# A change to a kernel

A Trainium2 kernel in Tile. Each change is traced through the code before it is run; then its result is given, and at the end why.

## The inputs

From the reference program:

~~~python
kernel_name = 'mk_xattn_ffn_d1_seqx_r4_fa3e8d'
~~~

The reference program's inputs, by name, type and shape:

~~~text
x: float32 [8, 256, 512]
fside_S2_0: float32 [256]
ctx_2048: float32 [8, 256, 512]
L0_xattn_k: float32 [32, 512]
L0_ffn_gate_w: float32 [8, 512]
L0_ffn_shared_wg: float32 [704, 512]
L0_ffn_shared_wu: float32 [704, 512]
L0_ffn_shared_wd: float32 [512, 704]
L0_ffn_exp_wg: float32 [8, 352, 512]
L0_ffn_exp_wu: float32 [8, 352, 512]
L0_ffn_exp_wd: float32 [8, 512, 352]
~~~

## The kernel

This version passes the check below. Parts that the changes do not touch are left out, as marked.

~~~python
from contextlib import ExitStack
import concourse.bass as bass
import concourse.tile as tile
from concourse import mybir
from concourse.masks import make_identity
from concourse._compat import with_exitstack
F32 = mybir.dt.float32
I32 = mybir.dt.int32
AF = mybir.ActivationFunctionType
ALU = mybir.AluOpType
AX = mybir.AxisListType
PE = mybir.EngineType.PE
P = 128
B, D, L = 8, 256, 512
NH = 8
H = D // NH
NT = 16
R = D // NT
NTOK = NT * P
NLB = L // P
NCHUNK = 4
TPC = NT // NCHUNK
TC = TPC * P
NEXP = 8
FF = 352
F_TILES = [(0, 128), (128, 128), (256, 96)]
SFF = 2 * FF
NSF = 6
LAST = SFF % P
SEVEN = 3
HT = TC // 2
NGU = 2 * NLB * FF
NWD = len(F_TILES) * L
Q = 32
NQ = P // Q
HALVES = 2 * NTOK // P
CPE = NTOK // P
SQUARES = (7, 8, 9, 11, 12, 13, 14)
NPURE, NMIX, NCOND = 26, NEXP, 16
NSURE, NHALF = NPURE + NMIX, NMIX + NCOND
NBLK = NPURE + NHALF
HP = P // 2
SIN, SOUT = (0, 0, 1, 1), (0, 1, 1, 0)
BIN, BOUT = (1, 3, 0, 2), (0, 2, 1, 3)
STRAIGHT, TURNED = (6, 7, 4, 5, 3, 2, 5, 4), (2, 3)
TZ = [(d, d - 1) for d in STRAIGHT] + [(d - 1, d) for d in TURNED] + [(1, 0), (0, 1)]
NTZ = len(TZ) * HP
TZ_AT = {(0, 3): 0, (1, 3): 2, (0, 1): 4, (1, 2): 4, (0, 2): 6, (2, 3): 8}
TZ_10, TZ_01 = 10, 11
H9 = 10
EPS = 1e-5
CTXBUFS, TZBUFS = 5, 3
WARM, FILL = 5, 3
SCALE = 2.5
# ... lines 55 to 69 left out
):
    nc = tc.nc
    V, G, A, T, S = nc.vector, nc.gpsimd, nc.scalar, nc.tensor, nc.sync
    ctx.enter_context(tc.manual_schedule())
    PS = bass.MemoryType.PSUM
    def pool(name, bufs=1, stack=ctx, **kw):
        return stack.enter_context(tc.tile_pool(name=name, bufs=bufs, **kw))
# ... lines 77 to 80 left out
    rows = pool("rows", 4)
    shp = pool("shp", stack=shared_scope)
    cvp = pool("cvp", 3, stack=conv_scope, side="right")
    ps_acc = pool("ps_acc", 3, stack=ps_scope, space=PS)
    ps_tp = pool("ps_tp", 2, stack=ps_scope, space=PS)
    x1, x2, ctxT, tzs = {}, {}, {}, {}
    def load_tile(t):
        if t < NT:
            x1[t] = cvp.tile([P, L], F32, tag="x1", name=f"x1_{t}")
            S.dma_start(out=x1[t], in_=xv[t])
            ctxT[t] = cvp.tile([P, NLB + 2, B, R], F32, tag="ctx", name=f"ctxT_{t}", bufs=CTXBUFS)
            S.dma_start(out=ctxT[t], in_=cT[t])
    def load_residual(t):
        if 0 <= t < NT:
            x2[t] = shp.tile([P, L], F32, tag="x2", name=f"x2_{t}", bufs=9)
            S.dma_start(out=x2[t], in_=x[t])
    def load_toeplitz(h):
        if h < H:
            tzs[h] = cvp.tile([P, NTZ], F32, tag="tz", name=f"tz_{h}", bufs=TZBUFS)
            S.dma_start(out=tzs[h], in_=toep[h])
# ... lines 101 to 104 left out
    ones = const.tile([P, P], F32, name="ones")
    G.memset(ones, 1.0)
    A.activation(const.tile([P, 1], F32, name="table_first"), ones[:, :1], AF.Sqrt)
    filler = rows.tile([P, 2 * P], F32, tag="xg", name="filler")
    G.memset(filler, 0.0)
    ident = const.tile([P, P], F32, name="ident")
    make_identity(nc, ident)
    skip_sb = const.tile([P, D], F32, name="skip_sb")
    S.dma_start(out=skip_sb, in_=skip.partition_broadcast(P))
    gw_sb = const.tile([P, NLB, 32], F32, name="gw_sb")
    G.memset(gw_sb, 0.0)
    S.dma_start(out=gw_sb[:, :, :NEXP], in_=gwT.rearrange("(k p) e -> p k e", p=P))
    load_tile(2)
    rank = const.tile([P, NEXP], F32, name="rank")
    base = const.tile([P, NEXP], F32, name="base")
# ... lines 120 to 122 left out
    upper = const.tile([P, P], F32, name="upper")
# ... lines 124 to 133 left out
    def iota(name, n, step, mult, base=0, dtype=F32):
        t = const.tile([P, n], dtype, name=name)
        G.iota(
            t,
            pattern=[[step, n]],
            base=base,
            channel_multiplier=mult,
            allow_small_or_imprecise_dtypes=True,
        )
        return t
    tokoff = iota("tokoff", NT, P, 1, base=-NTOK)
    lane = iota("lane", 1, 0, 1)
    place = const.tile([P, NEXP], F32, name="place")
    G.tensor_copy(place, base)
    xn_d = dram.tile([NTOK + P, L], F32, name="xn_d")
    xv_d = [dram.tile([P, L], F32, name=f"xv_d{t}") for t in range(NT)]
    cv_d = {t: dram.tile([P, L], F32, name=f"cv_d{t}") for t in SQUARES}
    NCOL = NEXP * CPE
    table = dram.tile([P * NCOL, 2], F32, name="table")
    zero = rows.tile([P, L], F32, tag="xg", name="zero")
    G.memset(zero, 0.0)
    S.dma_start(out=table.rearrange("(p c) f -> p (c f)", p=P), in_=zero[:, : 2 * NCOL])
    S.dma_start(out=xn_d[NTOK:, :], in_=zero)
    S.dma_start(out=out[NTOK:, :], in_=zero)
    entries = const.tile([P, NCHUNK, TPC, 2, 2], F32, name="entries")
    masks = []
    for n in range(2):
# ... lines 161 to 163 left out
        masks.append(const.tile([P, 2 * TPC + 1, NEXP], F32, name=f"mask{n}"))
        G.memset(masks[n], 0.0)
    wshd = shp.tile([P, NSF, L], F32, name="wshd")
    wst_d = [dram.tile([P, 14 * P], F32, name=f"wst_d{ft}") for ft in range(NSF - 1)]
    raw, ups = {}, {}
    def raw_load(ft):
        tag, n = ("hT", NSF * TC) if ft % 2 == 0 else ("tb", 4 * TC)
        whole = shp.tile([P, n], F32, tag=tag, name=f"raw_{ft}")
        raw[ft] = whole[:, : 14 * P]
        S.dma_start(out=raw[ft][:, : 8 * P], in_=sgu[:, ft * 8 * P : (ft + 1) * 8 * P])
    def raw_sums(ft):
        def q(n):
            return raw[ft][:, n * 2 * P : (n + 1) * 2 * P]
        G.tensor_tensor(q(4), q(2), q(3), ALU.add)
        G.tensor_tensor(q(2), q(0), q(2), ALU.subtract)
        G.tensor_tensor(q(5), q(4), q(0), ALU.subtract)
        G.tensor_tensor(q(6), q(1), q(5), ALU.subtract)
    def raw_store(ft):
        S.dma_start(out=wst_d[ft], in_=raw.pop(ft))
    def load_up(n):
        if n >= NCHUNK * NSF:
            return
        c, ft = divmod(n, NSF)
        w = ups[n] = shp.tile([P, 14, P], F32, tag="wst", name=f"wst_{c}_{ft}", bufs=2)
        flat = w.rearrange("p n m -> p (n m)")
        if ft == NSF - 1 or c >= SEVEN:
            m = (8 if ft < NSF - 1 else 4) * P
            A.dma_start(out=flat[:, :m], in_=sgu[:, ft * 8 * P : ft * 8 * P + m])
        else:
            A.dma_start(out=flat, in_=wst_d[ft])
    def load_shared():
        S.dma_start(
            out=wshd[:, : NSF - 1], in_=sd[: (NSF - 1) * P].rearrange("(t p) d -> p t d", p=P)
        )
        for half in range(2):
            S.dma_start(
                out=wshd[half * LAST : (half + 1) * LAST, NSF - 1], in_=sd[(NSF - 1) * P :]
            )
    def stats(mv, n, src):
        st = small.tile([P, V.BN_STATS_DIM], F32, tag="st", name=f"st{n}")
        V.bn_stats(st, src)
        V.bn_aggr(mv, st)
    eps = const.tile([P, 1], F32, name="eps")
    G.memset(eps, EPS)
    def root(n, var, scale):
        r = small.tile([P, 1], F32, tag="rstd", name=f"rstd{n}", bufs=3)
        A.activation(r, var, AF.Sqrt, scale=scale, bias=eps)
        return r
    def sums_of(src, scratch, n):
        mean = small.tile([P, 1], F32, tag="mean", name=f"mean{n}")
        var = small.tile([P, 1], F32, tag="var", name=f"var{n}")
        A.activation(scratch, src, AF.Identity, accum_out=mean)
        A.mul(mean, mean, -1.0 / L)
        A.activation(scratch, src, AF.Square, bias=mean, accum_out=var)
        return mean, var
    def bias_of(n, mean, r):
        nb = small.tile([P, 1], F32, tag="nb", name=f"nb{n}", bufs=3)
        A.mul(nb, mean, r)
        return r, nb
    def rstd_of(mv, n):
        r = root(n, mv[:, 1:2], 1.0)
        V.reciprocal(r, r)
        nb = small.tile([P, 1], F32, tag="nb", name=f"nb{n}", bufs=3)
        V.scalar_tensor_tensor(nb, mv[:, 0:1], -1.0, r, ALU.mult, ALU.mult)
        return r, nb
    def normed(xn, src, rb):
        A.activation(xn, src, AF.Identity, scale=rb[0], bias=rb[1])
    def transposed(dst, src, n):
        pt = ps_tp.tile([P, NLB, P], F32, tag="tp", name=f"pt{n}")
        for k in range(NLB):
            T.transpose(pt[:, k, :], src[:, k * P : (k + 1) * P], ident)
        A.copy(dst, pt)
    vT, convT, xfT, xn1, xn2 = {}, {}, {}, {}, {}
    def make_first_vT():
        vT[0] = cvp.tile([P, NLB, B, R], F32, tag="vT", name="vT_0")
        xn = xn1.pop(0)
        pt = ps_tp.tile([P, NLB, P], F32, tag="tp", name="ptv_0")
        for mb in range(NLB):
            k = BIN.index(mb)
            T.transpose(pt[:, k, :], xn[:, k * P : (k + 1) * P], ident)
        first = BIN.index(0)
        for at in slice(first, first + 1), slice(0, first), slice(first + 1, NLB):
            A.copy(vT[0][:, at].rearrange("p k b r -> p k (b r)"), pt[:, at])
    def make_vT(t):
        vT[t] = cvp.tile([P, NLB, B, R], F32, tag="vT", name=f"vT_{t}")
        transposed(vT[t].rearrange("p k b r -> p k (b r)"), xn1.pop(t), f"v_{t}")
    xq = {}
    def quarters(key, rows_d):
        xq[key] = cvp.tile([P, NQ, P], F32, tag="xq", name=f"xq_{key[0]}{key[1]}", bufs=3)
        for q in range(NQ):
            S.dma_start(
                out=xq[key][q * Q : (q + 1) * Q],
                in_=rows_d[:, q * P : (q + 1) * P].rearrange("(c b) m -> b c m", b=Q),
            )
    def squares_T(dst, key):
        V.transpose(
            dst.rearrange("p k (c b) -> p c k b", b=Q),
            xq.pop(key).rearrange("p c (k a) -> p c k a", a=Q),
        )
    ahead = {}
    def first_sums(t):
        if t >= NT:
            return
        xn1[t] = cvp.tile([P, NQ, NLB, Q], F32, tag="xn1", name=f"xn1_{t}", bufs=2)
        ahead[t] = sums_of(x1[t], xn1[t].rearrange("p s k a -> p (s k a)"), f"1_{t}")
    def first_root(t):
        mean, var = ahead[t]
        ahead[t] = mean, root(f"1_{t}", var, 1.0 / L)
    def first_norm(t):
        mean, r = ahead.pop(t)
        V.reciprocal(r, r)
        rb = bias_of(f"1_{t}", mean, r)
        xn = xn1.pop(t)
        normed(xn, x1.pop(t).rearrange("p (k s a) -> p s k a", s=NQ, a=Q), rb)
        A.dma_start(out=xv_d[t], in_=xn.rearrange("p s k a -> p (s k a)"))
    def square_vT(t):
        vT[t] = cvp.tile([P, NLB, B, R], F32, tag="vT", name=f"vT_{t}")
        squares_T(vT[t].rearrange("p k b r -> p k (b r)"), ("v", t))
    def second_norm(t, rb):
        xn = cvp.tile([P, L], F32, tag="xn2", name=f"xn2_{t}", bufs=2)
        normed(xn, x2[t], rb)
        A.dma_start(out=xn_d[t * P : (t + 1) * P, :], in_=xn)
        if t < NT - 1:
            return
        xn2[t] = cvp.tile([P, NLB, NQ, Q], F32, tag="xn1", name="xn2_kqa", bufs=2)
        A.copy(xn2[t], xn.rearrange("p (q k a) -> p k q a", q=NQ, a=Q))
    def xfT_of(t):
        c, i = divmod(t, TPC)
        if i == 0:
            xfT[c] = shp.tile([P, NLB, TPC, P], F32, tag="xfT", name=f"xfT_{c}", bufs=2)
        return xfT[c][:, :, i, :]
    def square_xfT(t):
        squares_T(xfT_of(t), ("f", t))
    def make_xfT(t):
        transposed(xfT_of(t), xn2.pop(t).rearrange("p k q a -> p (k q a)"), f"f_{t}")
    kvs, kss, boths = {}, {}, {}
    def head_cols(h):
        t, hh = divmod(h, 2)
        return t, slice(hh * NH, (hh + 1) * NH)
    def make_kv(h):
# ... lines 304 to 306 left out
        kv = cvp.tile([P, NLB, B, NH, NH], F32, tag="kv", name=f"kv_{h}")
        for mb in range(NLB):
            at = BIN.index(mb)
            G.tensor_tensor(
                kv[:, at],
                vT[t][:, at, :, cols].unsqueeze(2).to_broadcast([P, B, NH, NH]),
                ctxT[t][:, at, :, cols].unsqueeze(3).to_broadcast([P, B, NH, NH]),
                ALU.mult,
            )
        kvs[h] = kv
        if h >= H9:
            ks = rows.tile([P, L], F32, tag="xg", name=f"ks_{h}")
            flat = kv.rearrange("p k b j i -> p k (b j i)")
            G.tensor_tensor(ks, flat[:, BIN.index(0)], flat[:, BIN.index(1)], ALU.add)
            td = cvp.tile([P, 2, P], F32, tag="td", name=f"td_{h}", bufs=2)
            tb = tzs[h][:, : 4 * P].rearrange("p (n m q) -> p n m q", n=2, m=2)
            G.tensor_tensor(td, tb[:, :, 0], tb[:, :, 1], ALU.subtract)
            kss[h] = ks, td
    def conv_products(h):
        kv, tz = kvs.pop(h).rearrange("p k b j i -> p k (b j i)"), tzs.pop(h)
        nine = h >= H9
        if nine:
            ks, td = kss.pop(h)
            same = ps_acc.tile([P, 2, L], F32, tag="acc", name=f"same_{h}")[:, 0]
        pss = {
            n: ps_acc.tile([P, 2, B, NH, NH], F32, tag="acc", name=f"cv_{h}_{n}")
# ... lines 333 to 335 left out
        banks = [pss[n // 2][:, n % 2].rearrange("p b j i -> p (b j i)") for n in places]
# ... lines 337 to 341 left out
        def product(lb, w, x, cols=whole):
            here = [n for n in range(2) if cols.start <= n * HP < cols.stop]
            first = left[lb][here[0]] == total[lb][here[0]]
            for n in here:
                left[lb][n] -= 1
            return T.matmul(
                banks[lb][cols],
                lhsT=w,
                rhs=x,
                start=first,
                stop=all(left[lb][n] == 0 for n in here),
            )
        def of(at, n=2, rows=whole):
            return tz[rows, at * HP : (at + n) * HP]
        def diagonal():
            def corner(lb, same_in, same_out):
                n = SIN[lb] if same_in else 1 - SIN[lb]
                at = TZ_01 if (n == 0) == (same_in == same_out) else TZ_10
                cols = half[SOUT[lb] if same_out else 1 - SOUT[lb]]
                return product(lb, of(at, 1, half[n]), kv[half[n], BIN.index(lb)], cols)
# ... lines 362 to 365 left out
            tc.add_manual_dep(
# ... lines 367 to 377 left out
        else:
            order = [(0, 1), (2, 3)]
            T.matmul(same, lhsT=of(TZ_AT[0, 2]), rhs=ks, start=True, stop=True)
            again, turned = [
                rows.tile([P, L], F32, tag="xg", name=f"{name}_{h}") for name in ("same", "turned")
# ... lines 383 to 387 left out
        for pair in order:
# ... lines 389 to 398 left out
    def weigh(h, n, ps):
        t, cols = head_cols(h)
        if t not in convT:
            convT[t] = cvp.tile([P, NLB, B, R], F32, tag="conv", name=f"convT_{t}", bufs=2)
# ... lines 403 to 406 left out
        prod = cvp.tile([P, 2 * B, NH, NH], F32, tag="prod", name=f"prod_{h}_{n}", bufs=1)
# ... lines 408 to 421 left out
    BY_HEAD = "p k b (h i) -> p (k b h) i"
    def skip_products(h):
        if h >= H:
            return
        t, cols = head_cols(h)
        if t not in skips:
            skips[t] = cvp.tile([P, NLB, B, R], F32, tag="skip", name=f"skip_{t}")
        G.tensor_tensor(
            skips[t].rearrange("p k b r -> p (k b) r")[:, :, cols],
            kvs[h].rearrange("p k b j i -> p (k b) (j i)")[:, :, :: NH + 1],
            skip_sb[:, h * NH : (h + 1) * NH].unsqueeze(1).to_broadcast([P, NLB * B, NH]),
            ALU.mult,
        )
    def skip_sum(t):
        if t >= NT:
            return
        n = 2 * B * 2
        sums[t] = small.tile([P, 3 * n], F32, tag="w", name=f"w_{t}")
        V.tensor_reduce(
            sums[t][:, : 2 * n], skips[t].rearrange(BY_HEAD, i=NH), AX.X, ALU.add
        )
    def skip_turn(t):
        if t >= NT:
            return
        n = 2 * B * 2
        for half in range(2):
            A.copy(
                sums[t][half * HP : (half + 1) * HP, 2 * n :],
                sums[t][(1 - half) * HP : (2 - half) * HP, :n],
            )
    def skip_spread(t):
        if t >= NT:
            return
        G.tensor_tensor(
            skips[t].rearrange(BY_HEAD, i=NH),
            ctxT[t][:, 2:].rearrange(BY_HEAD, i=NH),
            sums.pop(t)[:, 2 * B * 2 :].unsqueeze(2).to_broadcast([P, NLB * B * 2, NH]),
            ALU.mult,
        )
    def add_skip(t):
        V.tensor_tensor(convT[t], convT[t], skips.pop(t), ALU.add)
    res = {}
    def residual_T(t):
        pt = ps_tp.tile([P, NLB, P], F32, tag="tp", name=f"ptr_{t}")
        for k in range(NLB):
            T.transpose(pt[:, k, :], convT[t][:, k].rearrange("p b r -> p (b r)"), ident)
        res[t] = pt
    def residual_squares(t):
        rt = rows.tile([P, NQ, NLB, Q], F32, tag="xT", name=f"rt_{t}", bufs=3)
# ... lines 471 to 474 left out
        S.dma_start(out=cv_d[t], in_=rt.rearrange("p j k a -> p (j k a)"))
        rd = rows.tile([P, NQ, NLB, Q], F32, tag="xT", name=f"rd_{t}", bufs=3)
# ... lines 477 to 482 left out
    def add_residual(t):
        if t not in SQUARES:
            add_residual_T(t)
            return
        V.tensor_tensor(x2[t], x2[t], res.pop(t), ALU.add)
    def add_residual_T(t):
        ps = res.pop(t).rearrange("p k (i a) -> p k i a", a=Q)
        v = x2[t].rearrange("p (i k a) -> p k i a", i=NQ, a=Q)
        V.tensor_tensor(v, v, ps, ALU.add)
    lg, plT, picks = {}, {}, {}
    scatters = []
    def route_logits(c):
        pl = ps_tp.tile([P, TC], F32, tag="tp", name=f"pl_{c}")
        for k in range(NLB):
            T.matmul(
                pl[32 * k : 32 * (k + 1)],
                lhsT=gw_sb[:, k, :],
                rhs=xfT[c][:, k].rearrange("p i t -> p (i t)"),
                start=True,
                stop=True,
            )
        lg[c] = small.tile([P, TC], F32, tag="lg", name=f"lg_{c}")
        A.copy(lg[c], pl)
    def route_T(c):
        plT[c] = ps_tp.tile([P, TPC, P], F32, tag="tp", name=f"plT_{c}")
        for i in range(TPC):
            T.transpose(plT[c][:, i, :], lg[c][:, i * P : (i + 1) * P], ident)
    shape = [P, TPC, NEXP]
    def along(t):
        return t.unsqueeze(2).to_broadcast(shape)
    def route_scores(c):
        logit = small.tile(shape, F32, tag="logit", name=f"logit_{c}")
        V.tensor_reduce(
            logit,
            plT[c].rearrange("p i (k e) -> p i e k", k=NLB)[:, :, :NEXP, :],
            AX.X,
            ALU.add,
        )
        A.activation(plT[c][:, :, :NEXP], logit, AF.Sigmoid)
    def route_pick(c):
        def rt(name, s=shape, dtype=F32):
            return small.tile(s, dtype, tag=name, name=f"{name}_{c}")
        ps = plT.pop(c)
        def pt(n, m=NEXP):
            return ps[:, :, 32 * n : 32 * n + m]
# ... lines 528 to 530 left out
        for n in range(2):
            src = left if n else score
            top.append(rt(f"top{n}", [P, TPC]))
            sel.append(rt(f"sel{n}"))
            V.tensor_reduce(top[n], src, AX.X, ALU.max)
            V.tensor_tensor(key, src, along(top[n]), ALU.is_equal)
            V.tensor_tensor(key, key, rank.unsqueeze(1).to_broadcast(shape), ALU.mult)
            V.tensor_reduce(best, key, AX.X, ALU.max)
            V.tensor_tensor(sel[n], key, along(best), ALU.is_equal)
            if n == 0:
                V.scalar_tensor_tensor(left, sel[0], -2.0, score, ALU.mult, ALU.add)
        second, den = pt(3, 1)[:, :, 0], ps[:, :, 3 * 32 + 1]
        V.tensor_reduce(second, left, AX.X, ALU.max)
        V.tensor_tensor(den, top[0], second, ALU.add)
        V.tensor_scalar(den, den, 1e-20, 1.0 / SCALE, ALU.add, ALU.mult)
        V.reciprocal(den, den)
        entry = entries[:, c]
        for n in range(2):
            V.tensor_tensor(entry[:, :, n, 1], top[n], den, ALU.mult)
        mask = masks[c % 2]
        V.tensor_tensor(key, key, along(best), ALU.is_equal)
# ... lines 552 to 554 left out
    def route_ranks(c):
        _, _, mask = picks[c]
        ps = ps_tp.tile([P, TPC + 1, NEXP], F32, tag="tp", name=f"rk_{c}")
        for n in range(TPC + 1):
            T.matmul(
                ps.rearrange("p i e -> p (i e)"),
                lhsT=ones if n else upper,
                rhs=mask[:, TPC - n : 2 * TPC + 1 - n].rearrange("p i e -> p (i e)"),
                start=(n == 0),
                stop=(n == TPC),
            )
        ranks[c] = ps
    def route_places(c):
        def rt(name, s=shape, dtype=F32):
            return small.tile(s, dtype, tag=name, name=f"{name}_{c}")
        sel, entry, _ = picks.pop(c)
        ps = ranks.pop(c)
        pos = ps[:, :TPC]
        V.tensor_tensor(pos, pos, place.unsqueeze(1).to_broadcast(shape), ALU.add)
        V.tensor_tensor(place, place, ps[:, TPC], ALU.add)
        for n in range(2):
            at, to = rt("at"), rt(f"to{n}", [P, TPC], I32)
            V.tensor_tensor(at, pos, sel[n], ALU.mult)
            with nc.allow_low_precision(reason="whole numbers below 2**14"):
                V.tensor_reduce(to, at, AX.X, ALU.add)
            for i in range(TPC):
                ins = G.indirect_dma_start(
                    out=table,
                    out_offset=bass.IndirectOffsetOnAxis(ap=to[:, i : i + 1], axis=0),
                    in_=entry[:, i, n, :],
                    in_offset=None,
                    bounds_check=P * NCOL - 1,
                    oob_is_err=True,
                )
                tc.declare_no_dep(ins.ins, group="table", reason="no two rows have one place")
                tc.add_to_no_dep_group("table", ins.ins)
                scatters.append(ins)
    hTs, tbs = {}, {}
    owed, owed_last = [], []
    def token_sums(c, engine):
        tb = tbs[c] = shp.tile([P, 4, 2, HT], F32, tag="tb", name=f"tb_{c}")
        b11, b12, b21, b22 = [
            xfT[c][:, k : k + 2].rearrange("p k i t -> p k (i t)")[:, :, n : n + HT]
            for k in (0, 2)
            for n in (0, HT)
        ]
        t1, t2, t3, t4 = [tb[:, n] for n in range(4)]
        engine.tensor_tensor(t1, b12, b11, ALU.subtract)
        engine.tensor_tensor(t2, b22, t1, ALU.subtract)
        engine.tensor_tensor(t4, b21, t2, ALU.subtract)
        engine.tensor_tensor(t3, b22, b12, ALU.subtract)
    def seven_step(c, ft):
        n = c * NSF + ft
        load_up(n + 1)
        w = ups.pop(n)
        if ft == 0:
            hTs[c] = shp.tile([P, NSF, TC], F32, tag="hT", name=f"hT_{c}")
        pair = ps_acc.tile([P, 2, TC], F32, tag="acc", name=f"gu_{c}_{ft}")
        first, second = slice(0, HT), slice(HT, TC)
        p11, p12, p21, p22 = [pair[:, n, at] for n in range(2) for at in (first, second)]
        g = shp.tile([P, TC], F32, tag="g", name=f"g_{c}_{ft}", bufs=2)
        u = hTs[c][:, ft, :]
        def rhs(k, at):
            return xfT[c][:, k : k + 2].rearrange("p k i t -> p k (i t)")[:, :, at]
        tb = tbs[c]
        for n, (ps, a, b, copy) in enumerate((
            (p22, 0, rhs(0, first), g[:, first]),
            (p12, 4, tb[:, 0], u[:, second]),
            (p11, 1, rhs(2, first), None),
            (p22, 5, tb[:, 1], g[:, second]),
            (p21, 3, tb[:, 3], None),
            (p12, 6, rhs(2, second), None),
            (p22, 2, tb[:, 2], u[:, first]),
        )):
            for k in range(2):
                T.matmul(
                    ps,
                    lhsT=w[:, 2 * a + k],
                    rhs=b[:, k],
                    start=n < 2 and k == 0,
                    stop=k == 1,
                    skip_group_check=True,
                )
            if copy is not None:
                A.copy(copy, ps)
        def rest():
            V.tensor_tensor(g, g, pair[:, 0], ALU.add)
            sg = shp.tile([P, TC], F32, tag="sg", name=f"sg_{c}_{ft}", bufs=1)
            A.activation(sg, g, AF.Sigmoid)
            V.tensor_tensor(u, u, pair[:, 1], ALU.add)
            G.tensor_tensor(sg, sg, g, ALU.mult)
            owed_last.append(lambda: V.tensor_tensor(u, u, sg, ALU.mult))
        owed.append(rest)
    def up_step(c, ft):
        if c < SEVEN and ft < NSF - 1:
            seven_step(c, ft)
            return
        n = c * NSF + ft
        load_up(n + 1)
        w7 = ups.pop(n)
        if ft == 0:
            hTs[c] = shp.tile([P, NSF, TC], F32, tag="hT", name=f"hT_{c}")
        rhs = [xfT[c][:, k].rearrange("p i t -> p (i t)") for k in range(NLB)]
        pair = ps_acc.tile([P, 2, TC], F32, tag="acc", name=f"gu_{c}_{ft}")
        def product(n):
            ps = pair[:, n]
            for k in range(NLB):
                T.matmul(
                    ps, lhsT=w7[:, n * NLB + k], rhs=rhs[k], start=(k == 0), stop=(k == NLB - 1)
                )
            return ps
        if ft < NSF - 1:
            w = P
            g, u = product(0), product(1)
        else:
            w = LAST
            g = product(0)
            u = g[w:]
        sg = shp.tile([P, TC], F32, tag="g", name=f"sg_{c}_{ft}", bufs=2)
        A.activation(sg[:w], g[:w], AF.Sigmoid)
        def rest():
            V.tensor_tensor(sg[:w], sg[:w], g[:w], ALU.mult)
            if ft < NSF - 1:
                V.tensor_tensor(hTs[c][:, ft, :], sg, u, ALU.mult)
                return
            for half in range(2):
                V.tensor_tensor(
                    by_half(hTs[c][half * w : (half + 1) * w, ft], half),
                    by_half(sg[:w], half),
                    by_half(u, half),
                    ALU.mult,
                )
        owed.append(rest)
    def by_half(a, half):
        return a.rearrange("p (i h t) -> p i h t", h=2, t=P)[:, :, half]
    pair, both = [], []
    def down_step(c, i):
        settle()
        finish()
        t = c * TPC + i
        if i % 2 == 0:
            both.append(ps_acc.tile([P, 2, L], F32, tag="acc", name=f"dn_{t}"))
        ps = both[-1][:, i % 2]
        for ft in range(NSF - 1):
            T.matmul(
                ps,
                lhsT=hTs[c][:, ft, i * P : (i + 1) * P],
                rhs=wshd[:, ft, :],
                start=(ft == 0),
                stop=False,
            )
        pair.append((t, ps))
        if i % 2 == 0:
            return
        for half, (tt, pp) in enumerate(pair):
            at = slice(half * LAST, (half + 1) * LAST)
            j = tt - c * TPC
            T.matmul(
                pp,
                lhsT=hTs[c][at, NSF - 1, j * P : (j + 1) * P],
                rhs=wshd[at, NSF - 1, :],
                start=False,
                stop=True,
            )
        ready = pair[:]
        pair.clear()
        def rest():
            for tt, pp in ready:
                V.tensor_tensor(x2[tt], pp, x2[tt], ALU.add)
                S.dma_start(out=out[tt * P : (tt + 1) * P, :], in_=x2[tt])
        owed.append(rest)
    def down_steps(c, i, n):
        for j in range(i, i + n):
            down_step(c, j)
    steps = []
    for c in range(NCHUNK):
        steps += [(8 * c + 11, up_step, c, ft) for ft in range(NSF)]
        n = 2 if c < NCHUNK - 2 else 1
        steps += [(8 * c + 11, down_steps, c, i, n) for i in range(0, TPC, n)]
    def finish():
        while owed_last:
            owed_last.pop(0)()
    def settle():
        finish()
        while owed:
            owed.pop(0)()
    def g(name, s, dtype=F32):
        return const.tile(s, dtype, name=name)
    def block_experts():
        V.tensor_tensor(place, place, base, ALU.subtract)
        counts = small.tile([P, TC], F32, tag="lg", name="counts")
        full = counts[:, : NEXP * CPE].rearrange("p (e i) -> p e i", i=CPE)
        V.tensor_tensor(
# ... lines 748 to 759 left out
        gap = g("gap", [P, NEXP])
        V.tensor_scalar(gap, nblk, -1.0, float(CPE), ALU.mult, ALU.add)
        V.memset(gap[:, NEXP - 1 :], 1000.0)
        full_k = [P, NPURE, NEXP]
# ... lines 764 to 770 left out
        ek = g("ek", [P, NPURE], I32)
        with nc.allow_low_precision(reason="whole numbers below 8"):
            V.tensor_reduce(ek, past[:, :, : NEXP - 1], AX.X, ALU.add)
        V.tensor_tensor(past, past, gap.unsqueeze(1).to_broadcast(full_k), ALU.mult)
        col = g("col", [P, NPURE])
        V.tensor_reduce(col, past, AX.X, ALU.add)
        V.tensor_tensor(col, col, blockno, ALU.add)
        pick = g("pick", [P, NPURE])
        V.tensor_scalar(pick, col, lane, None, ALU.is_equal)
        return ek, pick, nblk, ends
    def half_experts(nblk, ends):
        odd = g("odd", [P, NEXP])
        V.scalar_tensor_tensor(odd, nblk, -float(P), place, ALU.mult, ALU.add)
        V.tensor_scalar(odd, odd, float(HP), None, ALU.is_gt)
        V.tensor_scalar(ends[:, :NEXP], ends[:, :NEXP], 2.0, None, ALU.mult)
        V.tensor_scalar(nblk, nblk, 2.0, None, ALU.mult)
        begin = g("begin", [P, 1])
        V.tensor_scalar_max(begin, ends[:, NEXP - 1 : NEXP], 2.0 * NPURE)
# ... lines 789 to 797 left out
        most = NEXP - 1
        V.tensor_scalar(skip_by[:, :NEXP], nblk, -1.0, float(HALVES), ALU.mult, ALU.add)
        V.tensor_tensor(skip_by[:, NEXP:-1], skip_by[:, :most], nblk[:, 1:], ALU.add)
        V.tensor_tensor(skip_by[:, NEXP:-1], skip_by[:, NEXP:-1], odd[:, :most], ALU.subtract)
# ... lines 802 to 806 left out
        past = small.tile([P, TC], F32, tag="lg", name="past_half")[:, : NHALF * 2 * NEXP]
# ... lines 808 to 813 left out
        )
        V.tensor_tensor(past, past, skip_by.unsqueeze(1).to_broadcast(segs), ALU.mult)
        half = g("half", [P, NHALF])
        V.tensor_reduce(half, past, AX.X, ALU.add)
# ... lines 818 to 825 left out
        eh = g("eh", [P, NHALF], I32)
        with nc.allow_low_precision(reason="whole numbers below 8"):
            V.tensor_reduce(eh, past[:, :, : NEXP - 1], AX.X, ALU.add)
        any_half = g("any_half", [P, 2, NHALF])
        for n in range(2):
            V.tensor_scalar(any_half[:, n], half, float(-n), lane2, ALU.add, ALU.is_equal)
        first_half = g("first_half", [P, NEXP])
        V.tensor_scalar(first_half, first_block, lane, None, ALU.is_equal)
        used = g("used", [P, 1], I32)
        V.tensor_copy(used, ends[:, 2 * NEXP - 1 :])
        return eh, any_half, first_half, used
    def load_table():
        tab = const.tile([P, P, 2], F32, name="tab")
        second, first = slice(HP, P), slice(0, HP)
        by_block = table.rearrange("(k b) f -> k b f", b=P)
        most = P - 16
        for p0, p1, to, k0, half in (
            (0, P, first, 0, second),
            (0, most, second, 1, first),
            (most, P - 1, second, most + 1, first),
            (P - 1, P, second, 0, first),
        ):
            ins = S.dma_start(out=tab[p0:p1, to], in_=by_block[k0 : k0 + p1 - p0, half])
            for s in scatters:
                tc.add_manual_dep(
                    ins.ins,
                    s.ins.name,
                    mybir.DependencyInfo(
                        mybir.DependencyClass.Sync, mybir.DependencyReason.DATA
                    ),
                    reason="the table's rows come from all of them",
                )
        return tab
# ... lines 859 to 861 left out
    def lay_rows(to, ps, name, at=slice(0, P)):
        spare = g(name, [P, to.shape[1]])
        V.tensor_scalar(spare[at], ps, 0.0, lane[at], ALU.is_equal, ALU.mult)
        V.scalar_tensor_tensor(to, ps, float(NTOK), spare[at], ALU.add, ALU.add)
    def slots(tab, pick):
        ps = ps_tp.tile([P, 2, NPURE], F32, tag="tp", name="slots_ps")
        for f in range(2):
            T.matmul(ps[:, f, :], lhsT=tab[:, :, f], rhs=pick, start=True, stop=True)
        lay_rows(row[:, :NPURE], ps[:, 0, :], "spare")
        V.tensor_copy(gate[:, :NPURE], ps[:, 1, :])
    def half_slots(any_half, first_half):
        ps = ps_tp.tile([P, 3, NHALF], F32, tag="tp", name="halves_ps")
# ... lines 874 to 883 left out
        for at, f, to in ((1, 0, 0), (1, 1, 1), (0, 0, 2)):
# ... lines 885 to 890 left out
            )
        for n, m in enumerate((NHALF, NMIX)):
            at, cols = halves[n], slice(NPURE, NPURE + m)
            lay_rows(row[at, cols], ps[at, 0, :m], f"spare_{n}", at)
            V.tensor_copy(gate[at, cols], ps[at, 1, :m])
        lay_rows(second_row, ps[halves[0], 2, :NMIX], "spare_2", halves[0])
    def first_of_all(t):
        mv = small.tile([P, V.BN_AGGR_DIM], F32, tag="mv", name=f"mvp_{t}")
        stats(mv, f"p_{t}", x1[t])
        xn1[t] = cvp.tile([P, L], F32, tag="xn1", name=f"xn1_{t}", bufs=2)
        r = root(f"p_{t}", mv[:, 1:2], 1.0)
        V.reciprocal(r, r)
        V.tensor_scalar(xn1[t], x1.pop(t), mv[:, 0:1], r, ALU.subtract, ALU.mult)
    first_of_all(0)
    warm = ps_acc.tile([P, 2, L], F32, tag="acc", name="warm")[:, 0, : 2 * P]
    def fill(n):
        for _ in range(n):
            T.matmul(warm, lhsT=ones, rhs=filler, start=True, stop=True)
# ... lines 909 to 936 left out
    def step():
        nonlocal done
        _, f, *a = next(todo)
        f(*a)
        done += 1
    for h in range(H):
        t, odd = divmod(h, 2)
        load_toeplitz(h + 2)
        if not odd:
            load_tile(t + 3)
            load_residual(t - 1)
        elif t == NT - 1:
            load_residual(t)
        if h == 9:
            load_shared()
        for f, ft in raw_plan.get(h, ()):
            if f is raw_load:
                f(ft)
        c, r = divmod(h - 10, 8)
        if c >= 0 and r == 2:
            route_scores(c)
        settle()
        if odd and t + 2 < NT:
            first_root(t + 2)
        pss = conv_products(h)
        if odd:
            skip_turn(t)
        if not odd:
            first_sums(t + 2)
        elif t + 2 < NT:
            first_norm(t + 2)
            quarters(("v", t + 2), xv_d[t + 2])
        nine, picks_here = h >= H9, c >= 0 and r == 2
        if not nine:
            weigh(h, 0, pss[0])
        if odd and t > 0:
            add_residual(t - 1)
            mv = small.tile([P, V.BN_AGGR_DIM], F32, tag="mv", name=f"mv_{h}")
# ... lines 975 to 977 left out
            nb = small.tile([P, 1], F32, tag="nb", name=f"nb2_{t}", bufs=3)
            V.tensor_scalar(nb, mv[:, 0:1], rt, -1.0, ALU.mult, ALU.mult)
            second_norm(t - 1, (rt, nb))
            quarters(("f", t - 1), xn_d[(t - 1) * P : t * P, :])
        if not odd and t > 0:
            add_skip(t - 1)
            if t - 1 in SQUARES:
                residual_squares(t - 1)
            if t + 1 < NT:
                square_vT(t + 1)
            if t > 1 and not picks_here:
                square_xfT(t - 2)
        if picks_here:
            route_pick(c)
        if c >= 0 and r == 4:
            route_places(c)
        if nine:
# ... lines 995 to 998 left out
        else:
            weigh(h, 1, pss[1])
        if not odd:
            skip_sum(t)
        if h == 0:
# ... lines 1004 to 1006 left out
        make_kv(h + 2)
        skip_products(h + 2)
        for f, ft in raw_plan.get(h, ()):
            if f is not raw_load:
                f(ft)
        if r == 0 and 0 <= c < SEVEN:
            token_sums(c, G)
        if h == 10:
            load_up(0)
        finish()
        while done < h - 10 + (h >= 29) + h // (H - 1) and steps[done][0] <= h:
            settle()
            step()
        if not odd and t > 0 and t - 1 not in SQUARES:
            residual_T(t - 1)
        if c >= 0:
            if r == 0:
                route_logits(c)
            if r == 1:
# ... lines 1026 to 1028 left out
    last_t, last_c = NT - 1, NCHUNK - 1
    settle()
    add_skip(last_t)
    square_xfT(last_t - 1)
    step()
    residual_T(last_t)
    settle()
    add_residual(last_t)
    mv = small.tile([P, V.BN_AGGR_DIM], F32, tag="mv", name="mv_last")
# ... lines 1038 to 1043 left out
    wgu_sb = wgu_pool.tile([P, NEXP, NGU], F32, name="wgu_sb")
    for e in range(NEXP):
        S.dma_start(out=wgu_sb[:, e], in_=egu[e])
    step()
    assert done == len(steps) - NSF - TPC
    route_logits(last_c)
    settle()
    step()
    route_T(last_c)
    route_scores(last_c)
    route_pick(last_c)
    settle()
    step()
    route_ranks(last_c)
# ... lines 1058 to 1060 left out
    tab = load_table()
    settle()
    for n in range(3):
        step()
        settle()
    step()
    slots(tab, pick)
    half_slots(any_half, first_half)
    settle()
    xn_q = xn_d.rearrange("t (q l) -> (t q) l", q=NQ)
    xgs, xTs, eks = {}, {}, {}
    late = []
    def send_late():
        while late:
            send, *half = late.pop()
            send(*half)
    picked_ds = {}
    def rows_in(b):
        return P if b < NSURE else HP
    def gather(b):
        n = rows_in(b)
        own = rows if b < NSURE else spare
        picked = own.tile([P, L], F32, tag="picked", name=f"picked_{b}", bufs=2 if b < NSURE else 1)
        G.indirect_dma_start(
            out=picked[:n],
            out_offset=None,
            in_=xn_d,
            in_offset=bass.IndirectOffsetOnAxis(ap=row[:n, b : b + 1], axis=0),
# ... lines 1089 to 1091 left out
        picked_d = dram.tile([n, L], F32, name=f"picked_d_{b}")
        S.dma_start(out=picked_d, in_=picked[:n])
        picked_ds[b] = picked_d
    def bring(b):
        n, picked_d = rows_in(b), picked_ds.pop(b)
        xgs[b] = (rows if b < NSURE else spare).tile([P, NQ, P], F32, tag="xg", name=f"xg_{b}")
        for q in range(NQ):
            S.dma_start(
                out=xgs[b][q * Q : (q + 1) * Q, : n // Q],
                in_=picked_d[:, q * P : (q + 1) * P].rearrange("(c b) m -> b c m", b=Q),
            )
    def load_ek(b):
        i = b - NPURE
        e = nc.values_load(
            ek[0:1, b : b + 1] if i < 0 else eh[0:1, i : i + 1], engines=[PE], min_val=0,
            max_val=NEXP - 1 if i >= 0 else min(b, NEXP - 1),
            skip_runtime_bounds_check_because="an expert is a count of at most seven",
        )
        eks[b] = [(slice(0, P if i < 0 else HP), e)]
        if 0 <= i < NMIX:
            eks[b].append((slice(HP, P), i))
    def weights(sb, b, e, at, n):
        most = NEXP if b >= NPURE else min(b + 1, NEXP)
        w = sb[:, :most].rearrange("p e f -> p (e f)")
        at = e * sb.shape[2] + at
        return w[:, at : at + n] if isinstance(e, int) else w[:, bass.ds(at, n)]
    def block_T(b):
        own = (rows, 3) if b < NSURE else (spare, 1)
        nq = rows_in(b) // Q
        xTs[b] = own[0].tile([P, NLB, NQ, Q], F32, tag="xT", name=f"xT_{b}", bufs=own[1])
        V.transpose(
            xTs[b][:, :, :nq].rearrange("p k c b -> p c k b"),
            xgs.pop(b)[:, :nq].rearrange("p c (k a) -> p c k a", a=Q),
        )
    AHEAD = 2
    FIRST = 7
# ... lines 1128 to 1136 left out
    for k in range(TPC):
        step()
        settle()
        if k <= AHEAD:
            block_T(seq[k])
# ... lines 1142 to 1144 left out
    wd_sb = wd_pool.tile([P, NEXP, NWD], F32, name="wd_sb")
    def load_wd(e):
        if e >= NEXP:
            return
        wde = wd_sb[:, e].rearrange("p (t d) -> p t d", d=L)
        S.dma_start(
            out=wde[:, 0:2, :], in_=ed[e, 0 : 2 * P].rearrange("(t p) d -> p t d", p=P)
        )
        S.dma_start(out=wde[: FF - 2 * P, 2, :], in_=ed[e, 2 * P : FF])
    for e in range(AHEAD):
        load_wd(e)
# ... lines 1156 to 1160 left out
    NF = len(F_TILES)
    hs, hTb = {}, {}
    def block_up(k, last):
        n = rows_in(k)
        ps = (ps_b if k < NSURE else ps_spare).tile([P, 2, L], F32, tag="up", name=f"up_{k}")
        for m in range(2):
            for j in range(NLB):
                for at, e in eks[k]:
                    T.matmul(
                        ps[at, m, :FF],
                        lhsT=xTs[k][:, j].rearrange("p c b -> p (c b)")[:, at],
                        rhs=weights(wgu_sb, k, e, (m * NLB + j) * FF, FF),
                        start=(j == 0),
                        stop=(j == NLB - 1),
                    )
        hk = (blk if k < NSURE else spare).tile([P, FF], F32, tag="h", name=f"h_{k}")
        A.activation(hk[:n], ps[:n, 0, :FF], AF.Sigmoid)
        V.tensor_tensor(hk[:n], hk[:n], ps[:n, 0, :FF], ALU.mult)
        xTs.pop(k)
        if not last:
            V.tensor_tensor(hk[:n], hk[:n], ps[:n, 1, :FF], ALU.mult)
            hs[k] = hk
            return
        hp = blk.tile([P, NF, NQ, Q], F32, tag="hp", name=f"hp_{k}", bufs=1)
        for q0, q1, n in ((0, NQ - 1, NF), (NQ - 1, NQ, NF - 1)):
            squares = slice(q0 * NF * Q, (q0 * NF + (q1 - q0) * n) * Q)
            V.tensor_tensor(
                hp[:, :n, q0:q1].rearrange("p t q a -> p q t a"),
                hk[:, squares].rearrange("p (q t a) -> p q t a", t=n, a=Q),
                ps[:, 1, squares].rearrange("p (q t a) -> p q t a", t=n, a=Q),
                ALU.mult,
            )
        hs[k] = hp
    def last_hT(k):
        hp = hs.pop(k).rearrange("p t q a -> p (t q a)")
        pt = ps_y.tile([P, NF, P], F32, tag="dn", name=f"hT_ps_{k}")
        hT = blk.tile([P, NF, NQ, Q], F32, tag="hT", name=f"hTb_{k}")
        for ft, (f0, fw) in enumerate(F_TILES):
            T.transpose(pt[:fw, ft], hp[:, f0 : f0 + fw], ident)
        A.copy(hT[:, : NF - 1].rearrange("p t c b -> p t (c b)"), pt[:, : NF - 1])
        V.tensor_copy(hT[:fw, NF - 1].rearrange("p c b -> p (c b)"), pt[:fw, NF - 1])
        hTb[k] = hT
    def block_hT(k):
        hk = hs.pop(k)
        hT = (blk if k < NSURE else spare).tile([P, NF, NQ, Q], F32, tag="hT", name=f"hTb_{k}")
        for c in range(rows_in(k) // Q):
            for q in range(NQ):
                n = min(NF, FF // Q - q * NF)
                V.transpose(
                    hT[q * Q : (q + 1) * Q, :n, c],
                    hk[c * Q : (c + 1) * Q, q * NF * Q : (q * NF + n) * Q].rearrange(
                        "p (t a) -> p t a", a=Q
                    ),
                )
        hTb[k] = hT
    def block_down(k):
        if k < NSURE:
            ps = ps_y.tile([P, L], F32, tag="dn", name=f"y_{k}")
        else:
            ps = ps_spare.tile([P, 2, L], F32, tag="up", name=f"y_{k}")[:, 0]
        hT = hTb.pop(k)
        for ft, (_, fw) in enumerate(F_TILES):
            for at, e in eks[k]:
                T.matmul(
# ... lines 1225 to 1230 left out
        y = (blk if k < NSURE else spare).tile([P, L], F32, tag="y", name=f"ys_{k}", bufs=4 if k < NSURE else 1)
        n = rows_in(k)
        A.activation(y[:n], ps[:n], AF.Copy, scale=gate[:n, k : k + 1])
        def send(at, index, col):
            G.indirect_dma_start(
                out=out,
                out_offset=bass.IndirectOffsetOnAxis(
                    ap=index[: at.stop - at.start, col : col + 1], axis=0
                ),
                in_=y[at],
                in_offset=None,
                bounds_check=NTOK + P - 1,
                oob_is_err=True,
                compute_op=ALU.add,
            )
        send(eks[k][0][0], row, k)
        if len(eks[k]) > 1:
            late.append((send, slice(HP, P), second_row, k - NPURE))
    more = nc.values_load(
        used[0:1, 0:1], min_val=2 * NPURE, max_val=2 * NPURE + NHALF,
        skip_runtime_bounds_check_because="the rows fill at most so many halves",
    )
    def rest_of_blocks():
        with tc.If(more > 2 * NPURE + NMIX):
            for b in range(NSURE, NBLK):
                gather(b)
                bring(b)
                load_ek(b)
                block_T(b)
                block_up(b, False)
                block_hT(b)
                block_down(b)
# ... lines 1263 to 1285 left out
def _orders():
    import numpy as np
    l = np.arange(L).reshape(NLB, 2, HP)
    ins = [l[mb, ::-1] if SIN[mb] else l[mb] for mb in BIN]
    outs = [l[lb, ::-1] if SOUT[lb] else l[lb] for lb in BOUT]
    ins, outs = [np.concatenate(o).reshape(L) for o in (ins, outs)]
    return ins, outs, outs.reshape(NLB, NQ, Q).transpose(1, 0, 2).reshape(L)
def _laid_out(a):
    import numpy as np
    def by_quarter(w):
        return w.reshape(NQ, NLB, Q, -1).transpose(1, 0, 2, 3).reshape(L, -1)
    ins, outs, rows = _orders()
    a = {n: v[..., rows] if v.shape[-1] == L and n != "L0_xattn_k" else v for n, v in a.items()}
    a["L0_ffn_shared_wd"], a["L0_ffn_exp_wd"] = (
        a["L0_ffn_shared_wd"][rows],
        a["L0_ffn_exp_wd"][:, rows],
    )
    ins, outs = np.argsort(rows)[ins], np.argsort(rows)[outs]
    lag = np.arange(HP)[None, :] - np.arange(HP)[:, None]
    padded = np.concatenate([np.zeros((H, P), np.float32), a["L0_xattn_k"]], axis=1)
    toep = np.concatenate(
# ... lines 1307 to 1339 left out
def kernel(**inputs):
# ... lines 1341 to 1346 left out
    for name, a in given.items():
        a = _np.ascontiguousarray(a)
        arrays[f"in_{name}_dram"] = a
        args.append(
            nc.dram_tensor(
# ... lines 1352 to 1354 left out
    args.append(nc.dram_tensor("out_0_dram", (NTOK + P, L), F32, kind="ExternalOutput").ap())
# ... lines 1356 to 1361 left out
~~~

## The check

Each version is built for the chip and then run in the instruction-level simulator with its race detector on. The run must end, and the outputs must be finite and agree with the reference within bounds. A version can fail by a data race, a semaphore race, a deadlock, NaN or inf, wrong values, a read of memory that it has not written, or a refusal by the build. The simulator fills memory that was never written with NaN and refuses most reads of bytes that still belong to an earlier tile. Tile gives a tile its slot at its first write; tiles of one tag take their slots in the order in which the code first writes them, while other ready work may be reordered; a deadlock over slots is found when the kernel is built.

## Change 1, to the kernel above

~~~diff
--- before.py
+++ after.py
@@ -184,7 +184,13 @@
         if n >= NCHUNK * NSF:
             return
         c, ft = divmod(n, NSF)
-        w = ups[n] = shp.tile([P, 14, P], F32, tag="wst", name=f"wst_{c}_{ft}", bufs=2)
+        if c >= SEVEN and ft in (2, 3):
+            if ft == 2:
+                both = shp.tile([P, 2, 8, P], F32, tag="tb", name=f"wst_{c}")
+                ups[n], ups[n + 1] = both[:, 0], both[:, 1]
+            w = ups[n]
+        else:
+            w = ups[n] = shp.tile([P, 14, P], F32, tag="wst", name=f"wst_{c}_{ft}", bufs=2)
         flat = w.rearrange("p n m -> p (n m)")
         if ft == NSF - 1 or c >= SEVEN:
             m = (8 if ft < NSF - 1 else 4) * P
@@ -590,7 +596,7 @@
                 tc.add_to_no_dep_group("table", ins.ins)
                 scatters.append(ins)
     hTs, tbs = {}, {}
-    owed, owed_last = [], []
+    owed = []
     def token_sums(c, engine):
         tb = tbs[c] = shp.tile([P, 4, 2, HT], F32, tag="tb", name=f"tb_{c}")
         b11, b12, b21, b22 = [
@@ -605,7 +611,6 @@
         engine.tensor_tensor(t3, b22, b12, ALU.subtract)
     def seven_step(c, ft):
         n = c * NSF + ft
-        load_up(n + 1)
         w = ups.pop(n)
         if ft == 0:
             hTs[c] = shp.tile([P, NSF, TC], F32, tag="hT", name=f"hT_{c}")
@@ -617,40 +622,54 @@
         def rhs(k, at):
             return xfT[c][:, k : k + 2].rearrange("p k i t -> p k (i t)")[:, :, at]
         tb = tbs[c]
-        for n, (ps, a, b, copy) in enumerate((
+        copied = []
+        for i, (ps, a, b, copy) in enumerate((
             (p22, 0, rhs(0, first), g[:, first]),
             (p12, 4, tb[:, 0], u[:, second]),
+            (p22, 5, tb[:, 1], g[:, second]),
             (p11, 1, rhs(2, first), None),
-            (p22, 5, tb[:, 1], g[:, second]),
+            (p12, 6, rhs(2, second), None),
             (p21, 3, tb[:, 3], None),
-            (p12, 6, rhs(2, second), None),
             (p22, 2, tb[:, 2], u[:, first]),
         )):
+            bank = ps is p11 or ps is p12
             for k in range(2):
-                T.matmul(
+                ins = T.matmul(
                     ps,
                     lhsT=w[:, 2 * a + k],
                     rhs=b[:, k],
-                    start=n < 2 and k == 0,
+                    start=i < 2 and k == 0,
                     stop=k == 1,
                     skip_group_check=True,
                 )
+                for other, c_ins in copied:
+                    if other is not bank:
+                        tc.declare_no_dep(ins.ins, c_ins.ins, reason="the copy reads the other bank")
+            if i == 3:
+                load_up(n + 1)
+                if n == SEVEN * NSF - 1:
+                    load_up(n + 3)
+                    load_up(n + 4)
             if copy is not None:
-                A.copy(copy, ps)
+                copied.append((bank, A.copy(copy, ps)))
         def rest():
-            V.tensor_tensor(g, g, pair[:, 0], ALU.add)
-            sg = shp.tile([P, TC], F32, tag="sg", name=f"sg_{c}_{ft}", bufs=1)
-            A.activation(sg, g, AF.Sigmoid)
-            V.tensor_tensor(u, u, pair[:, 1], ALU.add)
-            G.tensor_tensor(sg, sg, g, ALU.mult)
-            owed_last.append(lambda: V.tensor_tensor(u, u, sg, ALU.mult))
+            V.tensor_tensor(pair[:, 0], pair[:, 0], g, ALU.add)
+            A.activation(g, pair[:, 0], AF.Silu)
+            V.tensor_tensor(pair[:, 1], pair[:, 1], u, ALU.add)
+            V.tensor_tensor(u, pair[:, 1], g, ALU.mult)
         owed.append(rest)
     def up_step(c, ft):
         if c < SEVEN and ft < NSF - 1:
             seven_step(c, ft)
             return
         n = c * NSF + ft
-        load_up(n + 1)
+        if c < SEVEN:
+            load_up(n + 1)
+            if n == SEVEN * NSF - 1:
+                load_up(n + 3)
+                load_up(n + 4)
+        elif ft in (1, 2):
+            load_up(n + 3)
         w7 = ups.pop(n)
         if ft == 0:
             hTs[c] = shp.tile([P, NSF, TC], F32, tag="hT", name=f"hT_{c}")
@@ -671,9 +690,10 @@
             g = product(0)
             u = g[w:]
         sg = shp.tile([P, TC], F32, tag="g", name=f"sg_{c}_{ft}", bufs=2)
-        A.activation(sg[:w], g[:w], AF.Sigmoid)
+        A.activation(sg[:w], g[:w], AF.Silu if c < SEVEN else AF.Sigmoid)
         def rest():
-            V.tensor_tensor(sg[:w], sg[:w], g[:w], ALU.mult)
+            if c >= SEVEN:
+                V.tensor_tensor(sg[:w], sg[:w], g[:w], ALU.mult)
             if ft < NSF - 1:
                 V.tensor_tensor(hTs[c][:, ft, :], sg, u, ALU.mult)
                 return
@@ -690,7 +710,8 @@
     pair, both = [], []
     def down_step(c, i):
         settle()
-        finish()
+        if c == SEVEN - 1 and i == 0:
+            load_up(SEVEN * NSF + 1)
         t = c * TPC + i
         if i % 2 == 0:
             both.append(ps_acc.tile([P, 2, L], F32, tag="acc", name=f"dn_{t}"))
@@ -731,11 +752,7 @@
         steps += [(8 * c + 11, up_step, c, ft) for ft in range(NSF)]
         n = 2 if c < NCHUNK - 2 else 1
         steps += [(8 * c + 11, down_steps, c, i, n) for i in range(0, TPC, n)]
-    def finish():
-        while owed_last:
-            owed_last.pop(0)()
     def settle():
-        finish()
         while owed:
             owed.pop(0)()
     def g(name, s, dtype=F32):
@@ -953,9 +970,9 @@
             if f is raw_load:
                 f(ft)
         c, r = divmod(h - 10, 8)
+        settle()
         if c >= 0 and r == 2:
             route_scores(c)
-        settle()
         if odd and t + 2 < NT:
             first_root(t + 2)
         pss = conv_products(h)
@@ -1013,7 +1030,6 @@
             token_sums(c, G)
         if h == 10:
             load_up(0)
-        finish()
         while done < h - 10 + (h >= 29) + h // (H - 1) and steps[done][0] <= h:
             settle()
             step()
@@ -1174,8 +1190,7 @@
                         stop=(j == NLB - 1),
                     )
         hk = (blk if k < NSURE else spare).tile([P, FF], F32, tag="h", name=f"h_{k}")
-        A.activation(hk[:n], ps[:n, 0, :FF], AF.Sigmoid)
-        V.tensor_tensor(hk[:n], hk[:n], ps[:n, 0, :FF], ALU.mult)
+        A.activation(hk[:n], ps[:n, 0, :FF], AF.Silu)
         xTs.pop(k)
         if not last:
             V.tensor_tensor(hk[:n], hk[:n], ps[:n, 1, :FF], ALU.mult)
~~~

### Trace

1. The diff, hunk by hunk.
- `load_up`: for c = 3, ft 2 and 3, the weights go into a new tile `wst_3` of shape [P, 2, 8, P] on tag "tb"; other loads stay on "wst" (bufs=2).
- `owed_last` and `finish` are removed.
- `seven_step`: `load_up(n + 1)` moves to i == 3; products are reordered; `declare_no_dep` is added between matmuls and copies; the loop index becomes `i`.
- `rest` now writes sums into PSUM `pair`, uses Silu into `g`, and drops tile `sg`.
- `up_step`: new load schedule; Silu for c < 3.
- `down_step`: `load_up(19)` at c = 2, i = 0.
- Main loop: `settle()` moves ahead of `route_scores`.
- `block_up`: Silu replaces Sigmoid and multiply.

2. Is every weight index loaded before `ups.pop(n)`? n = 6c + ft. `load_up(0)` runs at h == 10. Steps 0 to 16 each load n + 1. Step 17 (c = 2, ft = 5) takes the `up_step` path and loads 18, 20, 21. The `n == 17` branch in `seven_step` is dead, since ft < 5 there. `down_step(2, 0)` loads 19. Step 18 loads nothing, step 19 loads 22, step 20 loads 23. Steps run up(2, 0..5), down(2), up(3, 0..5), so each index is in `ups` when popped.

3. Slots of "wst". First writes in order: 17, 18, 19, 22, 23. Load 18 takes the slot of 16, read by step 16. Load 19 takes the slot of 17, whose matmuls are written before `down_step(2, 0)`. Load 22 takes the slot of 18, read in step 18. Load 23 takes the slot of 19, read in step 19. Each wait points back to code written earlier, so no cycle forms.

4. Tag "tb". `tb_c` is 4·2·256 = 2048 floats, `raw` on this tag is 4·TC = 2048, and `wst_3` is 2·8·128 = 2048, so the slot does not grow. `wst_3` needs the slot of `tb_2`, last read in step 16. `token_sums` runs only for c < 3, at h = 10, 18, 26. With `done < h - 10 + (h >= 29) + ...` and 8 steps per chunk for c = 0, 1, step 17 of the weight index (list position 21) comes near h = 31, after `tb_2` is made. `raw_plan` is left out. The DMA fills `flat[:, :1024]` of `both[:, 0]` and `both[:, 1]`, and `w7[:, n * NLB + k]` reads indices 0 to 7, all written.

5. PSUM layout. `pair` is [P, 2, 512] fp32: `pair[:, 0]` is bank A with p11 (columns 0 to 255) and p12 (256 to 511); `pair[:, 1]` is bank B with p21 and p22. `bank` is True for A, False for B.

6. Written bits. `start` is set at i = 0 (bank B) and i = 1 (bank A), k = 0. The Trainium skill, "PSUM — Partial Sum Buffer", states that a start clears the bits of the whole bank and later matmuls overwrite where the bit is clear. So p11 (i = 3) and p21 (i = 5) overwrite, and i = 2, 4, 6 add.

7. Values. Name the products by a: M0, M4, M5, M1, M6, M3, M2. Copies: g first = M0; u second = M4; g second = M0 + M5; u first = M0 + M5 + M2. Final PSUM: p11 = M1, p12 = M4 + M6, p21 = M3, p22 = M0 + M5 + M2. The old order gives the same four copies and the same four final sums, provided each copy reads at its place.

8. The declared pairs. Copies: c0 (B, after i = 0), c1 (A, after i = 1), c2 (B, after i = 2), c6 (B, last). Declarations: i = 1 with c0; i = 2 with c1; i = 3 and i = 4 with c0, c2; i = 5 and i = 6 with c1. Each pair has the matmul in one bank and the copy in the other, and the copy's SBUF destination (`g`, `u`) is no operand of the matmul. The declarations are true.

9. Do the same-bank pairs stay ordered? i = 2 with c0, i = 3 and 4 with c1, i = 5 and 6 with c0 and c2 get no declaration, because `other is not bank` is False for them. Tile keeps the write-after-read edges there. One doubt: if Tile recorded only readers since the last write to the tile, an undeclared pair could lose its edge through a declared matmul in between, as i = 1 lies between c0 and i = 2. But i = 1 writes other bytes and another bank, so c0 remains an outstanding reader of p22 when i = 2 arrives. Likewise c1 remains a reader of p12 across i = 2. The read-after-write edges of each copy on its own matmul are untouched, since `copied` holds only earlier copies.

10. `rest`. `V.tensor_tensor(pair[:, 0], pair[:, 0], g, ALU.add)` has one PSUM input, one SBUF input and a 4-byte PSUM output, which the same skill page allows. No matmul follows on `pair`, so written bits play no part. `A.activation(g, pair[:, 0], AF.Silu)` gives x·sigmoid(x) of the full gate, equal to the old Sigmoid and multiply. Then bank B += u, and u = bank B · g, again one PSUM input. ScalarE reads bank A while VectorE works on bank B, or Tile serialises them. `g` is fully written by c0 and c2, `u` by c1 and c6.

11. Removal of `finish`. The deferred multiply into `u` now sits inside `rest`, run by `settle()`. `down_step` still calls `settle()` before its matmuls read `hTs[c]`. Tag "g" has bufs=2, and each `g` is released in its `rest`, written before the next step's copies through the `settle()` ahead of `step()`. After the loop one `step()` may follow left-out lines; two slots cover that.

12. The moved `load_up`. `A.dma_start` now follows c2 on the ScalarE queue and waits for the slot of n − 1, read by the previous step's matmuls. In step 17, load 20 waits on the readers of `tb_2` in step 16. These matmuls depend only on work written earlier, so the queue does not lock.

13. `up_step` with Silu. For c < 3 only ft = 5 arrives: `sg[:w]` = Silu(g), multiply skipped, then the halves multiply by `u`. For c = 3 Sigmoid and the multiply both remain. Both paths give the former value. `block_up` writes `hk[:n]` = Silu of `ps[:n, 0, :FF]`, the same rows as before. The Trainium skill, "ScalarE: Activation LUTs", lists Silu among the functions and says the compiler places table loads. Space shrinks by the tag "sg". Moving `settle()` before `route_scores` touches no shared tile.

14. Weighing. Loads match pops, slots form no cycle, sums match the old ones, and all operands are legal. The riskiest new access is the i = 2 matmul adding into p22 after copy c0 reads it; the line `if other is not bank:` leaves that pair undeclared and so ordered. The remaining risk is in the detector's handling of the declared pairs. The version is expected to pass.

Verdict before the run: it passes the check (chance of passing: 80 in 100).

### Result

The version passed the check.

## Why change 1 passed

A near version failed with a data race:

~~~text
PsumBankConflict: PSUM bank conflict (core 0): Activation READ(gu_0_0_1078) and the earlier PE WRITE(gu_0_0_1078) both use PSUM bank 4, partitions 0-31, and nothing orders them: the earlier instruction is PE instruction #260 and engine Activation is only synchronized with PE instructions through #258.
Prior Instruction I-1089 :  PE Matmult out=[dt.float32@gu_0_0_1078_set:[[1024, 128], [1, 256]]] in=[dt.float32@xfT_0_532_set+1536:[[2048, 128], [1, 256]], dt.float32@wst_0_0_984_set+384:[[1792, 128], [1, 128]]] start_tensor_calc=False stop_tensor_calc=True tile_size=(128, 128) tile_position=(0, 0) 
[cut]
~~~

From that version to this one:

~~~diff
--- before.py
+++ after.py
@@ -627,10 +627,11 @@
             (p22, 0, rhs(0, first), g[:, first]),
             (p12, 4, tb[:, 0], u[:, second]),
+            (p22, 5, tb[:, 1], g[:, second]),
             (p11, 1, rhs(2, first), None),
-            (p22, 5, tb[:, 1], g[:, second]),
+            (p12, 6, rhs(2, second), None),
             (p21, 3, tb[:, 3], None),
-            (p12, 6, rhs(2, second), None),
             (p22, 2, tb[:, 2], u[:, first]),
         )):
+            bank = ps is p11 or ps is p12
             for k in range(2):
                 ins = T.matmul(
@@ -643,9 +644,7 @@
                 )
                 for other, c_ins in copied:
-                    if other is not ps:
-                        tc.declare_no_dep(
-                            ins.ins, c_ins.ins, reason="the copy reads other columns of the banks"
-                        )
-            if i == 0:
+                    if other is not bank:
+                        tc.declare_no_dep(ins.ins, c_ins.ins, reason="the copy reads the other bank")
+            if i == 3:
                 load_up(n + 1)
                 if n == SEVEN * NSF - 1:
@@ -653,5 +652,5 @@
                     load_up(n + 4)
             if copy is not None:
-                copied.append((ps, A.copy(copy, ps)))
+                copied.append((bank, A.copy(copy, ps)))
         def rest():
             V.tensor_tensor(pair[:, 0], pair[:, 0], g, ALU.add)
~~~

The exposed place is the set of `tc.declare_no_dep` calls in `seven_step`. `pair` is [P, 2, 512] fp32, two banks: p11 and p12 share the first, p21 and p22 the second. The Trainium skill, "PSUM — Partial Sum Buffer", states the deciding rule: two engines on one bank and quadrant collide even on disjoint columns, so the guard goes by bank, not by address. `bank = ps is p11 or ps is p12` with `if other is not bank:` drops an edge only across banks; same-bank pairs keep Tile's ordering.

The near version tested `if other is not ps:`, which compares quarters. It freed the p11 matmuls from the copy of p12, and the p21 matmuls from the two earlier copies of p22. The message reports an Activation read and a PE write of `gu_0_0` in bank 4, unordered. The operands name the write: weight offset 384 is `w[:, 3]` (a = 1, k = 1), `xfT` offset 1536 is block 3, and the output carries no offset, so it is p11. The reader is the copy of p12 into `u[:, second]`, the only one of the four copies that reads p11's bank; Activation is synchronized through #258, two PE instructions before the write, which fits the last p12 matmul in that version's order. The original `seven_step` declared nothing, so all its edges stood. The skill page makes such an overlap a real error on trn2; neither version was run on a chip here.

The trace in hindsight. The forecast was right. Steps 5, 8 and 9 decided it: banks mapped, every declared pair across banks, every same-bank pair undeclared. Step 4's count holds: "8 steps per chunk" gives index 16 for up(2, 0), so weight step 17 runs when `done` is 21 and needs 21 < h − 10 + (h >= 29), first true at h = 31; that stands. Step 9 rested on a guess about Tile's reader tracking and argued mostly by bytes, where the rule is by bank; the pass settles that doubt and the detector's handling of declared pairs, in the simulator. Steps 4 and 11 leaned on left-out lines.

To carry over. When a change declares a matmul independent of a ScalarE or VectorE access to the same PSUM tile, map each slice to its 2 KiB bank and list every declared pair; slices on different columns of one bank and quadrant still need their ordering.
